# Adapter, attention, two feed-forward layers and a grid stencil per batch

A Trainium2 kernel in Tile, and a series of changes to it. Each change is traced through the code, then its result is given.

The kernel takes each batch through an adapter with a routed expert, attention with a feed-forward network, an expert feed-forward network, and a stencil update over a grid. `phase_a1` runs the first layer in `front` and the query, key and value projections in `back`. Operands there are split into float32r high and low parts, so that three matmuls form a product, and results are parked in DRAM tiles. `launch` interleaves Python generators through `run`: attention of the next batch is issued among the matmuls of `layer1`, and `layer3` of the previous batch among those of `layer2`. The tensor engine fills PSUM banks by tag, the scalar and vector engines empty them, the sync engine issues the DMAs, and the framework's dependency tracking places the semaphores. In `layer3` each partition holds four grid rows, neighbouring rows are shifted between partitions by DMA, and `beyond` extrapolates the outermost rows.

## The inputs

The reference program's inputs, by name, type and shape:

~~~text
x: float32 [8, 512, 512]
itok_B_0_15: int32 [8]
itok_B_34_63: int32 [8]
fside_Bx16xSxS_0: float32 [8, 16, 512, 512]
itok_B_0_7: int32 [8]
condB_dt: float32 [8]
mask_Bx1xSxS_bk0: bool [8, 1, 512, 512]
L0_cond_down_W: float32 [128, 512]
L0_cond_down_b: float32 [128]
L0_cond_up_W: float32 [512, 128]
L0_cond_up_b: float32 [512]
L0_cond_expert_W: float32 [16, 128, 128]
L0_cond_expert_b: float32 [16, 128]
L0_cond_domain_emb: float32 [16, 128]
L0_cond_ln_gamma: float32 [512]
L0_cond_ln_beta: float32 [512]
L1_cond_W_ada: float32 [512, 1024]
L1_cond_b_ada: float32 [1024]
L1_cond_Wq: float32 [512, 512]
L1_cond_bq: float32 [512]
L1_cond_Wk: float32 [512, 512]
L1_cond_bk: float32 [512]
L1_cond_Wv: float32 [512, 512]
L1_cond_bv: float32 [512]
L1_cond_Wo: float32 [512, 512]
L1_cond_bo: float32 [512]
L1_cond_W1: float32 [512, 2048]
L1_cond_b1: float32 [2048]
L1_cond_W2: float32 [2048, 512]
L1_cond_b2: float32 [512]
L1_cond_g2: float32 [512]
L1_cond_beta2: float32 [512]
L2_cond_Wi: float32 [8, 512, 2048]
L2_cond_bi: float32 [8, 2048]
L2_cond_Wo: float32 [8, 2048, 512]
L2_cond_bo: float32 [8, 512]
L2_cond_gamma: float32 [8, 512]
L2_cond_beta: float32 [8, 512]
L3_cond_A_grid: float32 [2, 512, 512]
L3_cond_B_grid: float32 [3, 512, 512]
~~~

## The kernel

This version passes the check below.

~~~python
import math
from contextlib import ExitStack
from itertools import chain
import numpy as np
import concourse.bass as bass
import concourse.tile as tile
from concourse import mybir
from concourse.bass import ds
from concourse.masks import make_identity
from concourse._compat import with_exitstack
F32 = mybir.dt.float32
BF = mybir.dt.bfloat16
FR = mybir.dt.float32r
I32 = mybir.dt.int32
U8 = mybir.dt.uint8
AF = mybir.ActivationFunctionType
ALU = mybir.AluOpType
PSUM = bass.MemoryType.PSUM
DRAM = bass.MemoryType.DRAM
P = 128
S = 512
D = 512
KC = D // P
H = 16
HD = 32
A = 128
NE0 = 16
NE2 = 8
FF = 2048
NF = FF // P
MASKED = -1.0e30
ORDER = mybir.DependencyInfo(mybir.DependencyClass.NoSync, mybir.DependencyReason.DATA)
JW = P + 2
EV = 4
LAG = 2
BEHIND = 2
AHEAD = 3
STEPS = [0, 0, 49, 48, 48, 48, 48, 32]
LO1, LO2 = "vv", "gg"
def run(main, *others):
    for n, _ in enumerate(main):
        for start, every, g in others:
            if n >= start and (n - start) % every == 0:
                next(g, None)
    for _, _, g in others:
        for _ in g:
            pass
class K:
    def __init__(self, tc, ins, outs, nb):
        self.tc, self.nc, self.i, self.o, self.nb = tc, tc.nc, ins, outs, nb
    def split(self, hi, lo, src, hi_eng="v", lo_eng="v"):
        nc = self.nc
        if hi_eng == "v":
            nc.vector.tensor_copy(hi, src)
        else:
            nc.scalar.activation(hi, src, AF.Copy)
        eng = nc.vector if lo_eng == "v" else nc.gpsimd
        return eng.tensor_tensor(lo, src, hi.bitcast(F32), ALU.subtract)
    def mm3(self, ps, terms, start=True, stop=True):
        n = len(terms)
        for t, (lh, ll, rh, rl) in enumerate(terms):
            mm = self.nc.tensor.matmul
            mm(ps, lh, rh, start=start and t == 0, stop=False)
            mm(ps, lh, rl, start=False, stop=False)
            mm(ps, ll, rh, start=False, stop=stop and t == n - 1)
    def setup(self, cp):
        nc, tc, i, nb = self.nc, self.tc, self.i, self.nb
        self.ident = cp.tile([P, P], F32, name="ident")
        make_identity(nc, self.ident)
        self.mhalf = cp.tile([P, KC], F32, name="mhalf")
        nc.gpsimd.memset(self.mhalf, -0.5)
        self.cols = cp.tile([P, i["cols"].shape[1]], F32, name="cols")
        nc.sync.dma_start(self.cols, i["cols"])
        c = self.cols
        self.c_downb, self.c_bada = c[:, 0:1], c[:, 1:9]
        self.c_bq, self.c_bk, self.c_bv, self.c_bo = c[:, 9:13], c[:, 13:17], c[:, 17:21], c[:, 21:25]
        self.c_b1, self.c_b2, self.c_g2, self.c_beta2 = c[:, 25:41], c[:, 41:45], c[:, 45:49], c[:, 49:53]
        ti = cp.tile([P, 3, nb], I32, name="ti")
        for n, k in enumerate(("tok0", "tok1", "tok2")):
            nc.sync.dma_start(ti[:, n, :], i[k].unsqueeze(0).to_broadcast([P, nb]))
        tf = cp.tile([P, 3, nb], F32, name="tf")
        nc.vector.tensor_copy(tf, ti)
        w = cp.tile([P, 4, nb], F32, name="tw")
        self.valid = cp.tile([P, nb], F32, name="valid")
        self.invalid = cp.tile([P, nb], F32, name="invalid")
        nc.vector.tensor_scalar(w[:, 0, :], tf[:, 0, :], 0.0, None, ALU.is_ge)
        nc.vector.tensor_scalar(w[:, 1, :], tf[:, 0, :], float(NE0), None, ALU.is_lt)
        nc.vector.tensor_tensor(self.valid, w[:, 0, :], w[:, 1, :], ALU.mult)
        nc.vector.tensor_scalar(self.invalid, self.valid, -1.0, 1.0, ALU.mult, ALU.add)
        self.idx = cp.tile([P, 2, nb], I32, name="idx")
        nc.vector.tensor_scalar(w[:, 2, :], tf[:, 0, :], 0.0, float(NE0 - 1), ALU.max, ALU.min)
        nc.vector.tensor_copy(self.idx[:, 0, :], w[:, 2, :])
        nc.vector.tensor_scalar(w[:, 3, :], tf[:, 2, :], 0.0, float(NE2), ALU.is_lt, ALU.mult)
        nc.vector.tensor_tensor(w[:, 3, :], w[:, 3, :], tf[:, 2, :], ALU.add)
        nc.vector.tensor_scalar(w[:, 3, :], w[:, 3, :], 0.0, float(NE2 - 1), ALU.max, ALU.min)
        nc.vector.tensor_copy(self.idx[:, 1, :], w[:, 3, :])
        dt = cp.tile([P, nb], F32, name="dt")
        nc.sync.dma_start(dt, i["dt"].unsqueeze(0).to_broadcast([P, nb]))
        self.b1s = cp.tile([P, NF], F32, name="b1s")
        nc.vector.tensor_scalar(self.b1s, self.c_b1, 0.851, None, ALU.mult)
        self.hdt = cp.tile([P, nb], F32, name="hdt")
        nc.vector.tensor_scalar(self.hdt, dt, 0.5, None, ALU.mult)
        self.tf = tf
        self.ada = cp.tile([P, 8, nb], F32, name="ada")
    def embed(self, sp, pp):
        nc, i, nb = self.nc, self.i, self.nb
        t = self.tf[:, 1, :]
        wada = []
        for n in range(2):
            w = sp.tile([P, KC, D], F32, tag="wst", bufs=2, name=f"wada{n}")
            nc.sync.dma_start(w, i["w_ada"][:, n * D : (n + 1) * D].rearrange("(c p) n -> p c n", p=P))
            wada.append(w)
        freq = sp.tile([P, 2], F32, name="freq")
        nc.sync.dma_start(freq, i["freq"])
        q = sp.tile([P, 4, nb], F32, name="q")
        qh = sp.tile([P, nb], FR, name="qh")
        v = nc.vector
        v.tensor_scalar(q[:, 0, :], t, 0.01, None, ALU.mult)
        v.tensor_copy(qh, q[:, 0, :])
        v.tensor_tensor(q[:, 1, :], q[:, 0, :], qh.bitcast(F32), ALU.subtract)
        v.scalar_tensor_tensor(q[:, 2, :], qh.bitcast(F32), -100.0, t, ALU.mult, ALU.add)
        v.scalar_tensor_tensor(q[:, 2, :], q[:, 1, :], -100.0, q[:, 2, :], ALU.mult, ALU.add)
        v.scalar_tensor_tensor(q[:, 3, :], q[:, 2, :], 0.01, q[:, 0, :], ALU.mult, ALU.add)
        v.tensor_scalar(q[:, 3, :], q[:, 3, :], 4000.0, None, ALU.mult)
        e = sp.tile([P, KC, nb], F32, name="e")
        k = sp.tile([P, KC, nb], F32, name="k")
        r = sp.tile([P, KC, nb], F32, name="r")
        for cc in range(KC):
            v.tensor_scalar(e[:, cc, :], q[:, 3, :], freq[:, cc % 2 : cc % 2 + 1], None, ALU.mult)
        big = 12582912.0
        for hf, quarter in ((0, 0.0), (1, 0.25)):
            sl = slice(2 * hf, 2 * hf + 2)
            v.tensor_scalar(k[:, sl, :], e[:, sl, :], float(np.float32(1.0 / (2.0 * math.pi))), quarter, ALU.mult, ALU.add)
        v.tensor_scalar(k, k, big, None, ALU.add)
        v.tensor_scalar(k, k, big, None, ALU.subtract)
        p1 = 6.28125
        p2 = float(np.float32(math.floor((2.0 * math.pi - p1) * 2.0**22) / 2.0**22))
        p3 = float(np.float32(2.0 * math.pi - p1 - p2))
        v.scalar_tensor_tensor(r, k, -p1, e, ALU.mult, ALU.add)
        v.scalar_tensor_tensor(r, k, -p2, r, ALU.mult, ALU.add)
        v.scalar_tensor_tensor(r, k, -p3, r, ALU.mult, ALU.add)
        v.tensor_scalar(r[:, 2:4, :], r[:, 2:4, :], math.pi / 2.0, None, ALU.add)
        pi = float(np.nextafter(np.float32(math.pi), np.float32(0)))
        v.tensor_scalar(r, r, -pi, pi, ALU.max, ALU.min)
        em = sp.tile([P, KC, nb], F32, name="em")
        nc.scalar.activation(em, r, AF.Sin)
        nc.scalar.activation(em, em, AF.Silu)
        for m in range(8):
            ps = pp.tile([P, nb], F32, tag="ps", bufs=3, name=f"ada{m}")
            for kc in range(KC):
                nc.tensor.matmul(ps, wada[m // 4][:, kc, m % 4 * P : (m % 4 + 1) * P], em[:, kc, :], start=kc == 0, stop=kc == KC - 1)
            v.tensor_scalar(self.ada[:, m, :], ps, self.c_bada[:, m : m + 1], None, ALU.add)
        v.tensor_scalar(self.ada[:, 0:4, :], self.ada[:, 0:4, :], 1.0, None, ALU.add)
    def setup_grids(self):
        nc, i = self.nc, self.i
        g, sp = nc.gpsimd, self.sp
        self.grid = []
        self.edge_d = [[[self.dp.tile([1, 8 * P], F32, name=f"edge{n}{jc}{e}") for e in range(2)] for jc in range(4)] for n in range(2)]
        for jc in range(4):
            t = []
            for n, tag in enumerate(("u", "ym", "yp", "vv", "lg")):
                t.append(sp.tile([P, 4, JW], F32, tag=tag, bufs=1, name=f"gin{jc}_{n}"))
                nc.sync.dma_start(t[n], i["grids"][jc][:, n])
            b2, b0, a0, b1, a1 = t
            o = sp.tile([P, 6, 4, JW], F32, tag="gr", bufs=1, name=f"gout{jc}")
            g.tensor_scalar(o[:, 0], b2, 0.5, 0.0, ALU.mult, ALU.add)
            g.tensor_tensor(o[:, 1], b0, a0, ALU.subtract)
            g.tensor_tensor(o[:, 2], b0, a0, ALU.add)
            g.tensor_tensor(o[:, 3], b1, a1, ALU.subtract)
            g.tensor_tensor(o[:, 4], b1, a1, ALU.add)
            g.tensor_tensor(o[:, 5], b0, b1, ALU.add)
            g.tensor_scalar(o[:, 5], o[:, 5], -2.0, 0.0, ALU.mult, ALU.add)
            d = self.dp.tile([P, 6, 4, JW], F32, name=f"grid{jc}")
            nc.sync.dma_start(d, o)
            self.grid.append(d)
            yield
    def rstd(self, pool, mv, eps, name):
        nc = self.nc
        n = mv.shape[1]
        ve = pool.tile([P, n], F32, tag="ve", name=f"ve_{name}")
        nc.vector.tensor_scalar(ve, mv[:, :, 1], eps, None, ALU.add)
        rs = pool.tile([P, n], F32, tag="rs", name=f"rs_{name}")
        nc.gpsimd.tensor_tensor(rs, ve, self.mhalf[:, 0:n], ALU.pow)
        return rs
    def phase_a1(self, kp):
        nc, tc, i, nb, dp = self.nc, self.tc, self.i, self.nb, self.dp
        v, s, g, pe, sy = nc.vector, nc.scalar, nc.gpsimd, nc.tensor, nc.sync
        self.x1_d, self.qk_d, self.v_d = [], [], []
        with ExitStack() as es:
            sp = es.enter_context(tc.tile_pool(name="a1", bufs=1))
            pp = es.enter_context(tc.tile_pool(name="a1ps", bufs=1, space=PSUM))
            def weight(wp, name, src, shape, scale=None):
                st = sp.tile([P, 4, D], F32, tag="wst", bufs=2, name=f"st_{name}")
                view = st if len(shape) == 3 and shape[1] == 4 and shape[2] == D else None
                if view is None:
                    n = shape[1] * (shape[2] if len(shape) == 3 else 1)
                    view = st.rearrange("p a b -> p (a b)")[:, 0:n]
                    if len(shape) == 3:
                        view = view.rearrange("p (a b) -> p a b", a=shape[1])
                sy.dma_start(view, src)
                if scale is not None:
                    v.tensor_scalar(view, view, scale, None, ALU.mult)
                hi = wp.tile(shape, FR, name=f"{name}h")
                lo = wp.tile(shape, FR, name=f"{name}l")
                self.split(hi, lo, view, "s", "v")
                return hi, lo
            dnh, dnl = weight(sp, "dn", i["downT"].rearrange("(c p) a -> p c a", p=P), [P, KC, A])
            uph, upl = weight(sp, "up", i["upT"], [P, D])
            qs = 1.0 / math.sqrt(HD)
            upb = sp.tile([P, D], F32, name="upb")
            sy.dma_start(upb, i["upb"].unsqueeze(0).to_broadcast([P, D]))
            gb = sp.tile([P, D], F32, name="gb")
            sy.dma_start(gb, i["ln0g"].unsqueeze(0).to_broadcast([P, D]))
            bb = sp.tile([P, D], F32, name="bb")
            sy.dma_start(bb, i["ln0b"].unsqueeze(0).to_broadcast([P, D]))
            bqs = kp.tile([P, KC], F32, name="bqs")
            v.tensor_scalar(bqs, self.c_bq, qs, None, ALU.mult)
            W = {}
            def front(b):
                xT = sp.tile([P, KC, S], F32, tag="xT", bufs=1, name=f"xT{b}")
                sy.dma_start(xT, i["xT"][b].rearrange("(c p) t -> p c t", p=P))
                xh = sp.tile([P, KC, S], FR, tag="xh", bufs=1, name=f"xh{b}")
                xl = sp.tile([P, KC, S], FR, tag="xl", bufs=1, name=f"xl{b}")
                for kc in range(KC):
                    self.split(xh[:, kc, :], xl[:, kc, :], xT[:, kc, :], "s", "v" if kc % 2 else "g")
                we = sp.tile([P, A], F32, tag="we", bufs=2, name=f"we{b}")
                ec = sp.tile([P, 2], F32, tag="ec", bufs=2, name=f"ec{b}")
                r = sy.value_load(self.idx[0:1, 0, b : b + 1], min_val=0, max_val=NE0 - 1)
                sy.dma_start(we, i["exW"][ds(r, 1)].rearrange("e p n -> p (e n)"))
                sy.dma_start(ec, i["exb"][ds(r, 1)].rearrange("e p n -> p (e n)"))
                t0 = sp.tile([P, A], F32, tag="wi", bufs=1, name=f"wi{b}")
                v.tensor_scalar(t0, self.ident, self.invalid[:, b : b + 1], None, ALU.mult)
                v.scalar_tensor_tensor(we, we, self.valid[:, b : b + 1], t0, ALU.mult, ALU.add)
                eb = sp.tile([P, 1], F32, tag="eb", bufs=2, name=f"eb{b}")
                v.scalar_tensor_tensor(eb, ec[:, 0:1], self.valid[:, b : b + 1], ec[:, 1:2], ALU.mult, ALU.add)
                weh = sp.tile([P, A], FR, tag="weh", bufs=2, name=f"weh{b}")
                wel = sp.tile([P, A], FR, tag="wel", bufs=2, name=f"wel{b}")
                self.split(weh, wel, we)
                ps = pp.tile([P, S], F32, tag="ps", bufs=3, name=f"dn{b}")
                self.mm3(ps, [(dnh[:, kc], dnl[:, kc], xh[:, kc], xl[:, kc]) for kc in range(KC)])
                h = sp.tile([P, S], F32, tag="h", bufs=2, name=f"h{b}")
                s.activation(h, ps, AF.Gelu, bias=self.c_downb)
                hh = sp.tile([P, S], FR, tag="hh", bufs=2, name=f"hh{b}")
                hl = sp.tile([P, S], FR, tag="hl", bufs=2, name=f"hl{b}")
                self.split(hh, hl, h)
                ps = pp.tile([P, S], F32, tag="ps", bufs=3, name=f"ex{b}")
                self.mm3(ps, [(weh, wel, hh, hl)])
                eh = sp.tile([P, S], FR, tag="hh", bufs=2, name=f"eh{b}")
                el = sp.tile([P, S], FR, tag="hl", bufs=2, name=f"el{b}")
                s.activation(eh, ps, AF.Identity, bias=eb)
                v.scalar_tensor_tensor(el, ps, eb, eh.bitcast(F32), ALU.add, ALU.subtract)
                xn = sp.tile([P, 4, D], F32, tag="xn", bufs=2, name=f"xn{b}")
                sy.dma_start(xn, i["x"][b].rearrange("(t p) d -> p t d", p=P))
                st = sp.tile([P, 4, 6], F32, tag="st", bufs=2, name=f"st{b}")
                mv = sp.tile([P, 4, 2], F32, tag="mv", bufs=2, name=f"mv{b}")
                for t in range(4):
                    g.tensor_tensor(xn[:, t, :], xn[:, t, :], upb, ALU.add)
                    ps = pp.tile([P, S], F32, tag="ps", bufs=3, name=f"up{b}_{t}")
                    tk = slice(t * P, (t + 1) * P)
                    self.mm3(ps, [(eh[:, tk], el[:, tk], uph, upl)])
                    v.tensor_tensor(xn[:, t, :], ps, xn[:, t, :], ALU.add)
                    v.bn_stats(st[:, t, :], xn[:, t, :])
                    v.bn_aggr(mv[:, t, :], st[:, t, :])
                rs = self.rstd(sp, mv, 1e-5, f"a{b}")
                st1 = sp.tile([P, 4, 6], F32, tag="st", bufs=2, name=f"st1{b}")
                mv1 = sp.tile([P, 4, 2], F32, tag="mv", bufs=2, name=f"mv1{b}")
                for t in range(4):
                    z = xn[:, t, :]
                    v.scalar_tensor_tensor(z, z, mv[:, t, 0:1], gb, ALU.subtract, ALU.mult)
                    v.scalar_tensor_tensor(z, z, rs[:, t : t + 1], bb, ALU.mult, ALU.add)
                    v.bn_stats(st1[:, t, :], z)
                    v.bn_aggr(mv1[:, t, :], st1[:, t, :])
                if b == 0:
                    self.embed(sp, pp)
                rs1 = self.rstd(sp, mv1, 1e-5, f"b{b}")
                nm1 = sp.tile([P, 4], F32, tag="nm1", bufs=2, name=f"nm1{b}")
                v.scalar_tensor_tensor(nm1, mv1[:, :, 0], -1.0, rs1, ALU.mult, ALU.mult)
                for t in range(4):
                    z = xn[:, t, :]
                    g.tensor_scalar(z, z, rs1[:, t : t + 1], nm1[:, t : t + 1], ALU.mult, ALU.add)
                x1h = kp.tile([P, KC, S], FR, tag="x1h", bufs=AHEAD, name=f"x1h{b}")
                x1l = kp.tile([P, KC, S], FR, tag="x1l", bufs=AHEAD, name=f"x1l{b}")
                x1_d = dp.tile([P, KC, S], F32, name=f"x1_d{b}")
                for dc in range(KC):
                    pt = pp.tile([P, S], F32, tag="tr", bufs=2, name=f"tr{b}_{dc}")
                    for t in range(4):
                        pe.transpose(pt[:, t * P : (t + 1) * P], xn[:, t, dc * P : (dc + 1) * P], self.ident)
                    x1 = sp.tile([P, S], F32, tag="x1", bufs=2, name=f"x1{b}_{dc}")
                    s.activation(x1, pt, AF.Identity, bias=self.ada[:, 4 + dc, b : b + 1], scale=self.ada[:, dc, b : b + 1])
                    self.split(x1h[:, dc, :], x1l[:, dc, :], x1)
                    sy.dma_start(x1_d[:, dc, :], x1)
                self.x1_d.append(x1_d)
                made[b] = x1h, x1l
            self.bqs, self.W, made = bqs, {}, {}
            banks = [lambda name: pp.tile([P, S], F32, tag="kq", bufs=3, name=name)]
            bank = lambda name: banks[-1](name)
            backs = chain.from_iterable(self.back(b, made.pop(b), kp, bank) for b in range(nb))
            for b in range(nb):
                with tc.high_priority(1000):
                    front(b)
                if b == 0:
                    for n in "qkv":
                        src = i[f"w{n}"].rearrange("(c p) n -> p c n", p=P)
                        self.W[n] = weight(kp, f"w{n}", src, [P, KC, D], qs if n == "q" else None)
                for _ in range(STEPS[b]):
                    next(backs)
            banks.append(self.side_bank)
            return backs
    def back(self, b, x1, kp, bank):
        nc, dp = self.nc, self.dp
        v, s, sy = nc.vector, nc.scalar, nc.sync
        x1h, x1l = x1
        qk_d = dp.tile([H, 3, HD, 2, S], F32, name=f"qk_d{b}")
        for n, (w, bias) in enumerate((("q", self.bqs), ("k", self.c_bk))):
            wh, wl = self.W[w]
            for m in range(KC):
                cs = slice(m * P, (m + 1) * P)
                for kc in range(KC):
                    yield
                    if kc == 0:
                        ps = bank(f"{w}{b}_{m}")
                    self.mm3(ps, [(wh[:, kc, cs], wl[:, kc, cs], x1h[:, kc], x1l[:, kc])], kc == 0, kc == KC - 1)
                ph = kp.tile([P, S], FR, tag="ph", bufs=2, name=f"{w}h{b}_{m}")
                pl = kp.tile([P, S], FR, tag="pl", bufs=2, name=f"{w}l{b}_{m}")
                s.activation(ph, ps, AF.Identity, bias=bias[:, m : m + 1])
                v.scalar_tensor_tensor(pl, ps, bias[:, m : m + 1], ph.bitcast(F32), ALU.add, ALU.subtract)
                for j, part in enumerate((ph, ph, pl) if n == 0 else (ph, pl, ph)):
                    sy.dma_start(qk_d[4 * m : 4 * m + 4, j, :, n], part.bitcast(F32))
        self.qk_d.append(qk_d)
        v_d = dp.tile([P, 4, D], F32, name=f"v_d{b}")
        wh, wl = self.W["v"]
        for t in range(4):
            tk = slice(t * P, (t + 1) * P)
            for kc in range(KC):
                yield
                if kc == 0:
                    ps = bank(f"v{b}_{t}")
                self.mm3(ps, [(x1h[:, kc, tk], x1l[:, kc, tk], wh[:, kc], wl[:, kc])], kc == 0, kc == KC - 1)
            vt = kp.tile([P, D], F32, tag="vt", bufs=2, name=f"vt{b}_{t}")
            s.activation(vt, ps, AF.Copy)
            sy.dma_start(v_d[:, t, :], vt)
        self.v_d.append(v_d)
    def launch(self):
        nb, tc = self.nb, self.tc
        self.n_ev = self.n_bank = self.n_side = self.n_pair = 0
        self.acc = self.last_func = None
        none = iter(())
        manual = lambda es: es.enter_context(tc.manual_schedule(engines={mybir.EngineType.PE}))
        with ExitStack() as es:
            with ExitStack() as before:
                kp = before.enter_context(tc.tile_pool(name="kp", bufs=1, side="right"))
                backs = self.phase_a1(kp)
                self.ap = es.enter_context(tc.tile_pool(name="at", bufs=1, reuse_waits="tile"))
                self.pp = es.enter_context(tc.tile_pool(name="mps", bufs=1, space=PSUM, reuse_waits="tile"))
                manual(es)
                run(backs, (0, 1, self.attention(0)))
            self.sp = es.enter_context(tc.tile_pool(name="m", bufs=1, side="right", reuse_waits="tile"))
            run(self.project(0))
            run(self.enter1(0))
            leave = none
            for b in range(nb):
                more = b + 1 < nb
                run(
                    self.layer1(b),
                    (0, 1, self.attention(b + 1) if more else none),
                    (12, 8, leave),
                    (16, 24, none if b else self.setup_grids()),
                )
                self.leave1(b)
                run(self.project(b + 1) if more else none)
                run(
                    self.layer2(b),
                    (8, 6, self.enter1(b + 1) if more else none),
                    (16, 8, self.layer3(b - 1) if b else none),
                )
                leave = self.leave2(b)
                next(leave)
            run(leave)
            run(self.layer3(nb - 1))
    def side_bank(self, name):
        self.n_side += 1
        return self.pp.tile([P, S], F32, tag=f"acc{self.n_side % 2}", bufs=1, name=name)
    def bank(self, shape, name):
        self.n_bank += 1
        n = self.n_bank % 6
        tag = "s" if self.acc is not None or n < 3 else ("acc2", "acc3", "h")[n - 3]
        return self.pp.tile(shape, F32, tag=tag, bufs=3 if tag == "s" else 1, name=name)
    def op_pair(self, name):
        self.n_pair += 1
        pool = self.ap if self.n_pair % 2 else self.sp
        return [pool.tile([P, KC, S], FR, tag=f"x{t}", bufs=1, name=f"{name}{t}") for t in "hl"]
    def attention(self, b):
        after = self.last_func
        nc, i, sp, pp = self.nc, self.i, self.ap, self.pp
        v, s, g, pe, sy = nc.vector, nc.scalar, nc.gpsimd, nc.tensor, nc.sync
        mk = sp.tile([P, 4, S], U8, tag="mk", bufs=1, name=f"mk{b}")
        sy.dma_start(mk, i["mask"][b].rearrange("(c p) k -> p c k", p=P))
        mn = sp.tile([P, 4, S], BF, tag="mn", bufs=1, name=f"mn{b}")
        g.tensor_scalar(mn, mk, MASKED, 0.0, ALU.mult, ALU.add)
        ch, cl = self.ctx = self.op_pair(f"ctx{b}")
        tiles = [(m, hf, h, c) for m in range(KC) for hf in range(2) for h in range(4) for c in range(2)]
        vts, qks, group = {}, {}, {}
        def scores(m, hf, h, c):
            nonlocal after, fs
            if (hf, h, c) == (0, 0, 0):
                vt = vts[m] = sp.tile([P, 4, P], F32, tag="vt", bufs=2, name=f"vt{b}_{m}")
                sy.dma_start(vt, self.v_d[b][:, :, m * P : (m + 1) * P])
            if (hf, c) == (0, 0):
                t = qks[m, h] = sp.tile([96, 2, S], FR, tag="qk", bufs=5, name=f"qk{b}_{m}_{h}")
                sy.dma_start(t.bitcast(F32), self.qk_d[b][4 * m + h].rearrange("j d n t -> (j d) n t"))
            if (h, c) == (0, 0):
                group[m, hf] = (
                    sp.tile([P, 4, 2], F32, tag="nmx", bufs=2, name=f"nmx{b}_{m}_{hf}"),
                    sp.tile([P, 2, 4], F32, tag="sm", bufs=3, name=f"sm{b}_{m}_{hf}"),
                    [],
                )
            nmx, sm, pts = group[m, hf]
            if c == 0:
                pts.append(sp.tile([P, 4, 256], F32, tag="pT", bufs=6, name=f"pT{b}_{m}_{hf}_{h}"))
                fs = sp.tile([P, 2, S], F32, tag="fs", bufs=2, name=f"fs{b}_{m}_{h}_{hf}")
                fsrc = i["fside"][b, 4 * m + h, hf * 256 : (hf + 1) * 256]
                sy.dma_start(fs, fsrc.rearrange("(c p) k -> p c k", p=P))
            qc = 2 * hf + c
            nm = f"{b}_{m}_{h}_{qc}"
            t = qks[m, h]
            g.tensor_tensor(fs[:, c, :], fs[:, c, :], mn[:, qc, :], ALU.add)
            ps = self.bank([P, S], f"sc{nm}")
            pe.matmul(ps, t[:, 0, qc * P : (qc + 1) * P], t[:, 1, :], start=True, stop=True)
            sb = sp.tile([P, S], F32, tag="sb", bufs=2, name=f"sb{nm}")
            v.tensor_tensor_reduce(sb, ps, fs[:, c, :], -1.0, 3.0e38, ALU.add, ALU.min, nmx[:, h, c : c + 1])
            pr = sp.tile([P, S], F32, tag="pr", bufs=BEHIND + 1, name=f"pr{nm}")
            ex = s.activation(pr, sb, AF.Exp, bias=nmx[:, h, c : c + 1], scale=-1.0, accum_out=sm[:, c, h : h + 1])
            if after is not None:
                self.tc.add_manual_dep(ex.ins, after.ins.name, ORDER, reason="one table after the other")
                after = None
            return pr
        def transposed(pr, m, hf, h, c):
            pt = self.bank([P, 4, P], f"pt{b}_{m}_{hf}_{h}_{c}")
            for kc in range(4):
                pe.transpose(pt[:, kc, :], pr[:, kc * P : (kc + 1) * P], self.ident)
            dst = group[m, hf][2][h][:, :, c * P : (c + 1) * P]
            if self.n_ev % EV == EV - 1:
                v.tensor_copy(dst, pt)
            else:
                s.activation(dst, pt, AF.Copy)
            self.n_ev += 1
        def weighted(m, hf):
            nm = f"{b}_{m}_{hf}"
            _, sm, pts = group.pop((m, hf))
            av = self.bank([P, 256], f"av{nm}")
            for kc in range(4):
                for h in range(4):
                    hs = slice(h * HD, (h + 1) * HD)
                    pe.matmul(av[hs, :], vts[m][:, kc, hs], pts[h][:, kc, :], start=kc == 0, stop=kc == 3)
            ri = sp.tile([P, 2, 4], F32, tag="ri", bufs=2, name=f"ri{nm}")
            v.reciprocal(ri, sm)
            rb = sp.tile([P, 2, 4, HD], F32, tag="rb", bufs=1, name=f"rb{nm}")
            v.tensor_copy(rb, ri.unsqueeze(3).to_broadcast([P, 2, 4, HD]))
            pR = self.bank([P, 2, P], f"pR{nm}")
            for c in range(2):
                pe.transpose(pR[:, c, :], rb[:, c].rearrange("p h d -> p (h d)"), self.ident)
            R = sp.tile([P, 256], F32, tag="R", bufs=1, name=f"R{nm}")
            s.activation(R, pR.rearrange("p c q -> p (c q)"), AF.Copy)
            ct = sp.tile([P, 256], F32, tag="ct", bufs=1, name=f"ct{nm}")
            v.tensor_tensor(ct, av, R, ALU.mult)
            qs = slice(hf * 256, (hf + 1) * 256)
            bv = self.c_bv[:, m : m + 1]
            s.activation(ch[:, m, qs], ct, AF.Identity, bias=bv)
            v.scalar_tensor_tensor(cl[:, m, qs], ct, bv, ch[:, m, qs].bitcast(F32), ALU.add, ALU.subtract)
        fs, waiting = None, []
        for n, tl in enumerate(tiles):
            waiting.append((scores(*tl), *tl))
            yield
            if len(waiting) > BEHIND:
                transposed(*waiting.pop(0))
            if n % 8 == 3 and n > 8:
                weighted(*tiles[n - 8][:2])
            yield
        for tl in waiting:
            transposed(*tl)
            yield
        weighted(*tiles[-1][:2])
        yield
    def stream(self, name, src, lo="gg"):
        sp = self.sp
        out = []
        for k in range(2):
            wt = sp.tile([P, 512], F32, tag=f"wt{k}", bufs=2, name=f"wt{name}_{k}")
            self.nc.sync.dma_start(wt, src[:, 512 * k : 512 * (k + 1)])
            wh = sp.tile([P, 512], FR, tag=f"wh{k}", bufs=2, name=f"wh{name}_{k}")
            wl = sp.tile([P, 512], FR, tag=f"wl{k}", bufs=2, name=f"wl{name}_{k}")
            self.split(wh, wl, wt, "s", lo[k])
            out.append((wh, wl))
        return out
    def norm(self, b, src, cols, eps):
        nc, sp, pp = self.nc, self.sp, self.pp
        zt = sp.tile([P, 4, D], F32, tag="zt", bufs=2, name=f"zt{b}_{eps}")
        st = sp.tile([P, 4, 6], F32, tag="st", bufs=2, name=f"st{b}_{eps}")
        mv = sp.tile([P, 4, 2], F32, tag="mv", bufs=2, name=f"mv{b}_{eps}")
        for t in range(4):
            pt = self.bank([P, S], f"nt{b}_{eps}_{t}")
            for dc in range(KC):
                nc.tensor.transpose(pt[:, dc * P : (dc + 1) * P], src[:, dc, cols(t)], self.ident)
            nc.scalar.activation(zt[:, t, :], pt, AF.Copy)
            nc.vector.bn_stats(st[:, t, :], zt[:, t, :])
            nc.vector.bn_aggr(mv[:, t, :], st[:, t, :])
            yield
        return zt, mv, self.rstd(sp, mv, eps, f"m{b}_{eps}")
    def project(self, b):
        nc, sp, pp = self.nc, self.sp, self.pp
        v, sy = nc.vector, nc.sync
        ch, cl = self.ctx
        x2 = sp.tile([P, KC, S], F32, tag="x2", bufs=1, name=f"x2_{b}")
        for dc in range(KC):
            if dc % 2 == 0:
                w = self.stream(f"o{b}_{dc}", self.i["wo"][dc // 2])
            wh, wl = w[dc % 2]
            x1 = sp.tile([P, S], F32, tag="ht", bufs=2, name=f"x1r{b}_{dc}")
            sy.dma_start(x1, self.x1_d[b][:, dc, :])
            ps = self.bank([P, S], f"wo{b}_{dc}")
            self.mm3(ps, [(wh[:, kc * P : (kc + 1) * P], wl[:, kc * P : (kc + 1) * P], ch[:, kc], cl[:, kc]) for kc in range(KC)])
            v.scalar_tensor_tensor(x2[:, dc, :], ps, self.c_bo[:, dc : dc + 1], x1, ALU.add, ALU.add)
            yield
        self.x2 = x2
    def enter1(self, b):
        nc, sp, pp, x2 = self.nc, self.sp, self.pp, self.x2
        v, s, pe = nc.vector, nc.scalar, nc.tensor
        zt, mv, rs = yield from self.norm(b, x2, lambda t: slice(t * P, (t + 1) * P), 1e-5)
        for _ in range(LAG):
            yield
        hh, hl = self.op_pair(f"h{b}")
        for t in range(4):
            z = zt[:, t, :]
            v.tensor_scalar(z, z, mv[:, t, 0:1], rs[:, t : t + 1], ALU.subtract, ALU.mult)
        for dc in range(KC):
            pt = self.bank([P, S], f"hT{b}_{dc}")
            for t in range(4):
                pe.transpose(pt[:, t * P : (t + 1) * P], zt[:, t, dc * P : (dc + 1) * P], self.ident)
            ht = sp.tile([P, S], F32, tag="ht", bufs=2, name=f"ht{b}_{dc}")
            s.activation(ht, pt, AF.Identity, bias=self.c_beta2[:, dc : dc + 1], scale=self.c_g2[:, dc : dc + 1])
            self.split(hh[:, dc, :], hl[:, dc, :], ht)
            yield
        self.entered = x2, hh, hl
    def ffn(self, nm, xh, xl, wsrc, bcols, func):
        nc, sp, pp = self.nc, self.sp, self.pp
        acc = self.acc = [pp.tile([P, S], F32, tag=f"acc{dc}", bufs=1, name=f"acc{nm}_{dc}") for dc in range(KC)]
        def second(f, w, gh, gl):
            wh, wl = w
            for dc in range(KC):
                cs = slice(dc * P, (dc + 1) * P)
                self.mm3(acc[dc], [(wh[:, cs], wl[:, cs], gh, gl)], f == 0, f == NF - 1)
                yield
        late = None
        for f in range(NF):
            (wh, wl), w2 = self.stream(f"{nm}_{f}", wsrc(f), LO1 if func is None else LO2)
            ps = pp.tile([P, S], F32, tag="h", bufs=1, name=f"h{nm}_{f}")
            for kc in range(KC):
                cs = slice(kc * P, (kc + 1) * P)
                self.mm3(ps, [(wh[:, cs], wl[:, cs], xh[:, kc], xl[:, kc])], kc == 0, kc == KC - 1)
                if kc < KC - 1:
                    yield
            gt = sp.tile([P, S], F32, tag="gt", bufs=1, name=f"g{nm}_{f}")
            bias = bcols[:, f : f + 1]
            if func is None:
                at = nc.scalar.activation(gt, ps, AF.Tanh, bias=self.b1s[:, f : f + 1], scale=0.851)
                nc.gpsimd.tensor_scalar(gt, gt, 0.5, 0.5, ALU.mult, ALU.add)
                nc.vector.scalar_tensor_tensor(gt, ps, bias, gt, ALU.add, ALU.mult)
            else:
                at = nc.scalar.activation(gt, ps, func, bias=bias)
            gh = sp.tile([P, S], FR, tag="gh", bufs=2, name=f"gh{nm}_{f}")
            gl = sp.tile([P, S], FR, tag="gl", bufs=2, name=f"gl{nm}_{f}")
            self.behind = self.split(gh, gl, gt)
            yield
            if late is not None:
                yield from second(*late)
            late = (f, w2, gh, gl)
        self.last_func = at
        yield from second(*late)
    def layer1(self, b):
        self.res, hh, hl = self.entered
        return self.ffn(f"1_{b}", hh, hl, lambda f: self.i["wf1"][f], self.c_b1, None)
    def leave1(self, b):
        sp, v = self.sp, self.nc.vector
        acc, x2 = self.acc, self.res
        xh, xl = self.op_pair(f"x3{b}")
        for dc in range(KC):
            x3 = sp.tile([P, S], F32, tag="ht", bufs=2, name=f"x3_{b}_{dc}")
            v.scalar_tensor_tensor(x3, acc[dc], self.c_b2[:, dc : dc + 1], x2[:, dc, :], ALU.add, ALU.add)
            self.split(xh[:, dc, :], xl[:, dc, :], x3)
        self.x3 = xh, xl
    def layer2(self, b):
        i, sp, sy = self.i, self.sp, self.nc.sync
        xh, xl = self.x3
        r = sy.value_load(self.idx[0:1, 1, b : b + 1], min_val=0, max_val=NE2 - 1)
        ec = sp.tile([P, NF + KC], F32, tag="ec", bufs=2, name=f"ec_{b}")
        sy.dma_start(ec, i["e2c"][ds(r, 1)].rearrange("e p n -> p (e n)"))
        self.e2 = r, ec
        return self.ffn(f"2_{b}", xh, xl, lambda f: i["wf2"][ds(r, 1), f].rearrange("e p n -> p (e n)"), ec, AF.Gelu)
    def leave2(self, b):
        nc, i, sp = self.nc, self.i, self.sp
        v, sy = nc.vector, nc.sync
        acc, (xh, xl), (r, ec) = self.acc, self.x3, self.e2
        rT = sp.tile([P, KC, S], F32, tag="zt", bufs=2, name=f"rT{b}")
        for dc in range(KC):
            bo = ec[:, NF + dc : NF + dc + 1]
            v.scalar_tensor_tensor(rT[:, dc, :], acc[dc], bo, xh[:, dc, :].bitcast(F32), ALU.add, ALU.add)
        for dc in range(KC):
            v.tensor_tensor(rT[:, dc, :], rT[:, dc, :], xl[:, dc, :].bitcast(F32), ALU.add)
        yield
        f, mv, rs = yield from self.norm(b, rT, lambda t: slice(t, None, 4), 1e-12)
        gb = []
        for n in range(2):
            t = sp.tile([P, D], F32, tag="ht", bufs=2, name=f"gb{b}_{n}")
            sy.dma_start(t, i["e2g"][ds(r, 1), n].to_broadcast([P, D]))
            gb.append(t)
        for t in range(4):
            z = f[:, t, :]
            v.scalar_tensor_tensor(z, z, mv[:, t, 0:1], gb[0], ALU.subtract, ALU.mult)
        for t in range(4):
            z = f[:, t, :]
            v.scalar_tensor_tensor(z, z, rs[:, t : t + 1], gb[1], ALU.mult, ALU.add)
        self.f = f
    def beyond(self, dst, Z, Y, sign, sl, shape, name):
        v = self.nc.vector
        w = [self.sp.tile(shape, F32, tag=f"by{n}", bufs=1, name=f"by{n}{name}") for n in range(2)]
        w, u = (x[sl] for x in w)
        tt, stt = v.tensor_tensor, v.scalar_tensor_tensor
        tt(w, Z(0), Y(0), ALU.add)
        tt(w, w, Z(2), ALU.add)
        tt(w, w, Y(2), ALU.add)
        stt(w, w, 4.0, Z(3), ALU.mult, ALU.subtract)
        tt(w, w, Y(3), ALU.subtract)
        stt(w, Z(1), -6.0, w, ALU.mult, ALU.add)
        stt(w, Y(1), -6.0, w, ALU.mult, ALU.add)
        tt(u, Z(0), Y(0), ALU.subtract)
        tt(u, u, Z(1), ALU.subtract)
        tt(u, u, Y(1), ALU.add)
        stt(u, u, 3.0, Z(2), ALU.mult, ALU.add)
        tt(u, u, Y(2), ALU.subtract)
        stt(w, u, float(sign), w, ALU.mult, ALU.add)
        v.tensor_scalar(dst, w, 0.5, None, ALU.mult)
    def layer3(self, b):
        nc, sp, f = self.nc, self.sp, self.f
        v, g, sy = nc.vector, nc.gpsimd, nc.sync
        tile_ = lambda shape, tag, jc, bufs=1: sp.tile(shape, F32, tag=tag, bufs=bufs, name=f"{tag}{b}_{jc}")
        for jc in range(4):
            c0 = jc * P
            gr = tile_([P, 6, 4, JW], "gr", jc)
            sy.dma_start(gr, self.grid[jc])
            l0, l1 = (1 if jc == 0 else 0), (JW - 1 if jc == 3 else JW)
            fw = f[:, :, c0 - 1 + l0 : c0 - 1 + l1]
            fo = f[:, :, c0 : c0 + P]
            own = slice(1, JW - 1)
            u = tile_([P, 4, JW], "u", jc)
            at = v.tensor_tensor(u[:, :, l0:l1], gr[:, 0, :, l0:l1], fw, ALU.mult)
            self.tc.add_manual_dep(at.ins, self.behind.ins.name, ORDER, reason="fills the second layer's time")
            for edge, o in ((0, 1), (JW - 1, -1)):
                if (edge == 0 and jc == 0) or (edge and jc == 3):
                    x = lambda k: u[:, :, edge + k * o : edge + k * o + 1]
                    v.tensor_tensor(x(0), x(1), x(2), ALU.subtract)
                    v.scalar_tensor_tensor(x(0), x(0), 3.0, x(3), ALU.mult, ALU.add)
            dd = tile_([P, 4, P], "dd", jc)
            v.tensor_tensor(dd, u[:, :, 2:JW], u[:, :, 0:P], ALU.subtract)
            vv = tile_([P, 10, P], "vv", jc)
            vm, vp = vv[:, 0:5], vv[:, 5:10]
            v.tensor_tensor(vp[:, 0:4], gr[:, 1, :, own], fo, ALU.mult)
            v.tensor_tensor(vp[:, 0:4], vp[:, 0:4], dd, ALU.add)
            v.tensor_tensor(vm[:, 1:5], gr[:, 2, :, own], fo, ALU.mult)
            v.tensor_tensor(vm[:, 1:5], vm[:, 1:5], dd, ALU.subtract)
            yield
            ed = tile_([16, 8, 16], "ed", jc, 2)
            for e in range(2):
                src = self.edge_d[b % 2][jc][e]
                sy.dma_start(src, vv[e * (P - 1) : e * (P - 1) + 1, 1:9].rearrange("o r c -> o (r c)"))
                src = src.rearrange("o (r w c) -> (o w) r c", c=16, r=8)
                sy.dma_start(ed[8 * e : 8 * e + 8], src[:, ::-1] if e else src)
            sy.dma_start(vm[1:P, 0, :], vm[0 : P - 1, 4, :])
            sy.dma_start(vp[0 : P - 1, 4, :], vp[1:P, 0, :])
            yield
            eo = tile_([16, 16], "eo", jc, 2)
            self.beyond(eo, lambda k: ed[:, k], lambda k: ed[:, 4 + k], 1, slice(0, 16), [16, 16], f"e{b}_{jc}")
            sy.dma_start(vm[0:1, 0, :].rearrange("o (w c) -> o w c", c=16), eo[0:8])
            sy.dma_start(vp[P - 1 : P, 4, :].rearrange("o (w c) -> o w c", c=16), eo[8:16])
            ym = tile_([P, 4, JW], "ym", jc)
            yp = tile_([P, 4, JW], "yp", jc)
            v.tensor_tensor(ym[:, :, 1:l1], gr[:, 3, :, 1:l1], f[:, :, c0 : c0 - 1 + l1], ALU.mult)
            v.tensor_tensor(yp[:, :, l0 : JW - 1], gr[:, 4, :, l0 : JW - 1], f[:, :, c0 - 1 + l0 : c0 + P], ALU.mult)
            al = (slice(None),)
            if jc == 0:
                c = lambda x: (lambda k: x[:, :, 1 + k])
                self.beyond(yp[:, :, 0], c(yp), c(ym), 1, al, [P, 4], f"f{b}")
            if jc == 3:
                c = lambda x: (lambda k: x[:, :, JW - 2 - k])
                self.beyond(ym[:, :, JW - 1], c(yp), c(ym), -1, al, [P, 4], f"r{b}")
            a = tile_([P, 4, P], "a", jc, 2)
            g.tensor_tensor(a, gr[:, 5, :, own], fo, ALU.mult)
            g.tensor_tensor(a, a, vp[:, 1:5], ALU.add)
            g.tensor_tensor(a, a, vm[:, 0:4], ALU.add)
            v.tensor_tensor(dd, ym[:, :, 2:JW], yp[:, :, 0:P], ALU.add)
            v.tensor_tensor(a, a, dd, ALU.add)
            v.scalar_tensor_tensor(a, a, self.hdt[:, b : b + 1], fo, ALU.mult, ALU.add)
            v.tensor_scalar(a, a, 0.0, None, ALU.max)
            sy.dma_start(self.o["out"][b].rearrange("(p i) d -> p i d", i=4)[:, :, c0 : c0 + P], a)
            yield
@with_exitstack
def tile_kernel(ctx: ExitStack, tc: tile.TileContext, ins, outs, nb):
    k = K(tc, ins, outs, nb)
    cp = ctx.enter_context(tc.tile_pool(name="const", bufs=1))
    k.dp = ctx.enter_context(tc.tile_pool(name="dram", bufs=1, space=DRAM))
    k.setup(cp)
    k.launch()
    return k
def _layout(n):
    c = np.ascontiguousarray
    col = lambda a: a.reshape(-1, P).T
    j = lambda *a: np.concatenate(a, axis=-1)
    w = lambda w1, w2: j(
        w1.reshape(w1.shape[:-2] + (KC, P, NF, P)).swapaxes(-4, -2).reshape(w1.shape[:-2] + (NF, P, KC * P)),
        w2.reshape(w2.shape[:-2] + (NF, P, D)),
    )
    half = D // 2
    freq = np.exp(np.arange(half, dtype=np.float32) * np.float32(-math.log(10000.0) / (half - 1))).astype(np.float32)
    e2 = lambda a: a.reshape(NE2, -1, P).swapaxes(1, 2)
    g = {k: np.asarray(a) for k, a in n.items()}
    L0 = lambda k: g["L0_cond_" + k]
    L1 = lambda k: g["L1_cond_" + k]
    L2 = lambda k: g["L2_cond_" + k]
    ag, bg = g["L3_cond_A_grid"], g["L3_cond_B_grid"]
    at = np.clip(np.arange(4)[:, None] * P - 1 + np.arange(JW)[None], 0, S - 1)
    grids = np.stack([bg[2], bg[0], ag[0], bg[1], ag[1]])[:, :, at].reshape(5, P, 4, 4, JW).transpose(3, 1, 0, 2, 4)
    out = {
        "x": g["x"],
        "xT": g["x"].swapaxes(1, 2),
        "tok0": g["itok_B_0_15"],
        "tok1": g["itok_B_34_63"],
        "tok2": g["itok_B_0_7"],
        "dt": g["condB_dt"],
        "fside": g["fside_Bx16xSxS_0"],
        "mask": g["mask_Bx1xSxS_bk0"][:, 0],
        "downT": L0("down_W").T,
        "upT": L0("up_W").T,
        "upb": L0("up_b"),
        "exW": L0("expert_W").swapaxes(1, 2),
        "exb": np.stack([L0("expert_b"), L0("domain_emb")], axis=-1),
        "ln0g": L0("ln_gamma"),
        "ln0b": L0("ln_beta"),
        "w_ada": L1("W_ada"),
        "wq": L1("Wq"),
        "wk": L1("Wk"),
        "wv": L1("Wv"),
        "wo": L1("Wo").reshape(KC, P, 2, 2, P).transpose(2, 1, 3, 0, 4).reshape(2, P, 1024),
        "wf1": w(L1("W1"), L1("W2")),
        "wf2": w(L2("Wi"), L2("Wo")),
        "e2c": j(e2(L2("bi")), e2(L2("bo"))),
        "e2g": np.stack([L2("gamma"), L2("beta")], axis=1),
        "cols": j(
            col(L0("down_b")), col(L1("b_ada")), col(L1("bq")), col(L1("bk")), col(L1("bv")), col(L1("bo")),
            col(L1("b1")), col(L1("b2")), col(L1("g2")), col(L1("beta2")),
        ),
        "freq": freq.reshape(2, P).T,
        "grids": grids,
    }
    return {k: c(a) for k, a in out.items()}
def kernel(**inputs):
    import concourse.bacc as bacc
    from concourse.bass_utils import run_bass_kernel_spmd as run
    nc = bacc.Bacc("TRN2", target_bir_lowering=False, num_devices=1)
    arrays = {f"in_{k}": a for k, a in _layout(inputs).items()}
    ins = {
        k[3:]: nc.dram_tensor(k, a.shape, mybir.dt.from_np(a.dtype), kind="ExternalInput").ap() for k, a in arrays.items()
    }
    shape = inputs["x"].shape
    outs = {"out": nc.dram_tensor("out", shape, F32, kind="ExternalOutput").ap()}
    with tile.TileContext(nc, schedule_with_timeline_sim=True) as tc:
        tile_kernel(tc, ins, outs, shape[0])
    r = run(nc, [arrays], core_ids=[0])
    return r.results[0]["out"]
~~~

## The check

Each version is built for the chip and then run in the instruction-level simulator with its race detector on. The run must end, and the outputs must be finite and agree with the reference within bounds. A version can fail by a data race (a PSUM bank conflict among them), a semaphore race, a deadlock, NaN or inf, wrong values, a read of memory that it has not written, or a refusal by the build. The simulator fills memory that was never written with NaN and refuses most reads of bytes that still belong to an earlier tile. Tile gives a tile its slot at its first write; tiles of one tag take their slots in the order in which the code first writes them, while other ready work may be reordered; a deadlock over slots is found when the kernel is built.

## Change 1, to the kernel above

~~~diff
--- before.py
+++ after.py
@@ -155,7 +155,7 @@
         nc, i = self.nc, self.i
         g, sp = nc.gpsimd, self.sp
         self.grid = []
-        self.edge_d = [[[self.dp.tile([1, 8 * P], F32, name=f"edge{n}{jc}{e}") for e in range(2)] for jc in range(4)] for n in range(2)]
+        self.edge_d = [[[self.dp.tile([1, 10 * P], F32, name=f"edge{n}{jc}{e}") for e in range(2)] for jc in range(4)] for n in range(2)]
         for jc in range(4):
             t = []
             for n, tag in enumerate(("u", "ym", "yp", "vv", "lg")):
@@ -661,8 +661,8 @@
                     v.scalar_tensor_tensor(x(0), x(0), 3.0, x(3), ALU.mult, ALU.add)
             dd = tile_([P, 4, P], "dd", jc)
             v.tensor_tensor(dd, u[:, :, 2:JW], u[:, :, 0:P], ALU.subtract)
-            vv = tile_([P, 10, P], "vv", jc)
-            vm, vp = vv[:, 0:5], vv[:, 5:10]
+            vv = tile_([P, 2, 5, P], "vv", jc)
+            vm, vp = vv[:, 0], vv[:, 1]
             v.tensor_tensor(vp[:, 0:4], gr[:, 1, :, own], fo, ALU.mult)
             v.tensor_tensor(vp[:, 0:4], vp[:, 0:4], dd, ALU.add)
             v.tensor_tensor(vm[:, 1:5], gr[:, 2, :, own], fo, ALU.mult)
@@ -671,9 +671,9 @@
             ed = tile_([16, 8, 16], "ed", jc, 2)
             for e in range(2):
                 src = self.edge_d[b % 2][jc][e]
-                sy.dma_start(src, vv[e * (P - 1) : e * (P - 1) + 1, 1:9].rearrange("o r c -> o (r c)"))
-                src = src.rearrange("o (r w c) -> (o w) r c", c=16, r=8)
-                sy.dma_start(ed[8 * e : 8 * e + 8], src[:, ::-1] if e else src)
+                sy.dma_start(src, vv[e * (P - 1) : e * (P - 1) + 1].rearrange("o n r c -> o (n r c)"))
+                src = src.rearrange("o (r w c) -> (o w) r c", c=16, r=10)
+                sy.dma_start(ed[8 * e : 8 * e + 8], src[:, 8:0:-1] if e else src[:, 1:9])
             sy.dma_start(vm[1:P, 0, :], vm[0 : P - 1, 4, :])
             sy.dma_start(vp[0 : P - 1, 4, :], vp[1:P, 0, :])
             yield
~~~

The change reshapes `vv` to `[P, 2, 5, P]`, enlarges `edge_d` to ten rows, and copies a partition's whole `vv` row out before selecting eight rows into `ed`. Two things are to be checked: whether every byte of `vv` that the copy to `edge_d` reads has been written by then, and whether `8:0:-1` and `1:9` give `ed` the row order `beyond` expects.

Four vector instructions write to `vv` before the copy; they cover `vp[:, 0:4]` and `vm[:, 1:5]`, eight of the ten rows. The other two are `vm` row 0, floats 0 to 127 of a partition, and `vp` row 4, floats 1152 to 1279. Their writers are the two shifting DMAs and the two DMAs from `eo`, all later in the code.

The new copy takes `vv[e * (P - 1) : e * (P - 1) + 1]` whole, all ten rows of partitions 0 and 127. In `layer3(0)` with `jc` 0 the slot of tag `vv` last held a `gin{jc}_{n}` tile of 520 floats. Row 0 still belongs to it, and floats 1152 onward lie past it, in right-side space, most of which `kp` held before pool `m` opened. The read meets bytes of earlier tiles.

`1:9` yields `vm` 1 to 4 then `vp` 0 to 3, and `8:0:-1` the reverse, which is the order `beyond` expects. Rows 0 and 9 never enter `ed`, so a chip would copy stale numbers to DRAM and ignore them; the simulator refuses the read.

Verdict: it reads memory that it has not written, or goes out of bounds.

Result: the version read memory that it had not written, or went out of bounds.

~~~text
RuntimeError: Attempt to read data for sbuf tensor vv0_0_10037 (id: 1823) accessed memory that's potentially conflicting with
  - wvh_395 (line 203, id: 75)
  - gin3_3_6264 (line 162, id: 1055)
~~~

## Change 2, to the kernel above

~~~diff
--- before.py
+++ after.py
@@ -661,26 +661,21 @@
                     v.scalar_tensor_tensor(x(0), x(0), 3.0, x(3), ALU.mult, ALU.add)
             dd = tile_([P, 4, P], "dd", jc)
             v.tensor_tensor(dd, u[:, :, 2:JW], u[:, :, 0:P], ALU.subtract)
-            vv = tile_([P, 10, P], "vv", jc)
-            vm, vp = vv[:, 0:5], vv[:, 5:10]
+            vp = tile_([P, 5, P], "vp", jc)
+            vm = tile_([P, 5, P], "vm", jc)
             v.tensor_tensor(vp[:, 0:4], gr[:, 1, :, own], fo, ALU.mult)
             v.tensor_tensor(vp[:, 0:4], vp[:, 0:4], dd, ALU.add)
             v.tensor_tensor(vm[:, 1:5], gr[:, 2, :, own], fo, ALU.mult)
             v.tensor_tensor(vm[:, 1:5], vm[:, 1:5], dd, ALU.subtract)
             yield
-            ed = tile_([16, 8, 16], "ed", jc, 2)
-            for e in range(2):
-                src = self.edge_d[b % 2][jc][e]
-                sy.dma_start(src, vv[e * (P - 1) : e * (P - 1) + 1, 1:9].rearrange("o r c -> o (r c)"))
-                src = src.rearrange("o (r w c) -> (o w) r c", c=16, r=8)
-                sy.dma_start(ed[8 * e : 8 * e + 8], src[:, ::-1] if e else src)
+            s0, s1 = slice(0, 1), slice(96, 128)
+            self.beyond(vm[s0, 0, :], lambda k: vm[s0, k + 1, :], lambda k: vp[s0, k, :], 1, s0, [P, P], f"t{b}_{jc}")
+            lg = tile_([P, P], "lg", jc)
+            self.beyond(lg[s1, :], lambda k: vm[s1, 4 - k, :], lambda k: vp[s1, 3 - k, :], -1, s1, [P, P], f"l{b}_{jc}")
             sy.dma_start(vm[1:P, 0, :], vm[0 : P - 1, 4, :])
             sy.dma_start(vp[0 : P - 1, 4, :], vp[1:P, 0, :])
-            yield
-            eo = tile_([16, 16], "eo", jc, 2)
-            self.beyond(eo, lambda k: ed[:, k], lambda k: ed[:, 4 + k], 1, slice(0, 16), [16, 16], f"e{b}_{jc}")
-            sy.dma_start(vm[0:1, 0, :].rearrange("o (w c) -> o w c", c=16), eo[0:8])
-            sy.dma_start(vp[P - 1 : P, 4, :].rearrange("o (w c) -> o w c", c=16), eo[8:16])
+            sy.dma_start(vp[P - 1 : P, 4, :], lg[P - 1 : P, :])
+            yield
             ym = tile_([P, 4, JW], "ym", jc)
             yp = tile_([P, 4, JW], "yp", jc)
             v.tensor_tensor(ym[:, :, 1:l1], gr[:, 3, :, 1:l1], f[:, :, c0 : c0 - 1 + l1], ALU.mult)
~~~

The change splits `vv` into tiles `vp` and `vm`, and computes the two edge rows with `beyond` directly on partition slices, through `lg`, instead of gathering them into `ed`. Two things are to be checked: whether sign -1 with the `vm` and `vp` arguments gives the last edge's former value, and whether `vp`, `vm` and the larger `by0`, `by1` fit in SBUF beside the remaining tags.

In `beyond`, `w` is a sum symmetric in `Z` and `Y`, while `u` becomes 3(Z0 - Y0 - Z1 + Y1) + Z2 - Y2, which changes sign when they are swapped. The old reversed strip gave Z(k) = `vp` row 3-k and Y(k) = `vm` row 4-k with sign 1. The new call swaps the two and passes -1, so the value is the same up to rounding. Its operands all start at partition 96, `lg[P - 1 : P, :]` supplies `vp` row 4 of partition 127, and the two shifts and the first `beyond` fill the remaining edge rows before `a` reads them.

Pool `m` now needs 2080 bytes per partition each for `vv` and `lg`, 2560 each for `vp` and `vm`, and 512 each for `by0` and `by1`. With its other tags it comes to about 115,500 bytes. Pool `at` takes 93,408, and `const` about 1,600 for eight batches. The sum stays under 211,000, and the Trainium skill's page "SBUF — State Buffer" leaves about 208 KiB, 212,992 bytes. Both places hold.

Verdict: it passes the check.

Result: the version passed the check.

## Change 3, on top of change 2

~~~diff
--- before.py
+++ after.py
@@ -668,14 +668,19 @@
             v.tensor_tensor(vm[:, 1:5], gr[:, 2, :, own], fo, ALU.mult)
             v.tensor_tensor(vm[:, 1:5], vm[:, 1:5], dd, ALU.subtract)
             yield
-            s0, s1 = slice(0, 1), slice(96, 128)
-            self.beyond(vm[s0, 0, :], lambda k: vm[s0, k + 1, :], lambda k: vp[s0, k, :], 1, s0, [P, P], f"t{b}_{jc}")
-            lg = tile_([P, P], "lg", jc)
-            self.beyond(lg[s1, :], lambda k: vm[s1, 4 - k, :], lambda k: vp[s1, 3 - k, :], -1, s1, [P, P], f"l{b}_{jc}")
+            ed = tile_([16, 2, 4, 16], "ed", jc, 2)
+            win = lambda x: x.rearrange("r (w c) -> w r c", c=16)
+            sy.dma_start(ed[0:8, 0], win(vm[0, 1:5, :]))
+            sy.dma_start(ed[0:8, 1], win(vp[0, 0:4, :]))
+            sy.dma_start(ed[8:16, 0], win(vp[P - 1, 3::-1, :]))
+            sy.dma_start(ed[8:16, 1], win(vm[P - 1, 4:0:-1, :]))
             sy.dma_start(vm[1:P, 0, :], vm[0 : P - 1, 4, :])
             sy.dma_start(vp[0 : P - 1, 4, :], vp[1:P, 0, :])
-            sy.dma_start(vp[P - 1 : P, 4, :], lg[P - 1 : P, :])
-            yield
+            yield
+            eo = tile_([16, 16], "eo", jc, 2)
+            self.beyond(eo, lambda k: ed[:, 0, k, :], lambda k: ed[:, 1, k, :], 1, slice(0, 16), [16, 16], f"e{b}_{jc}")
+            sy.dma_start(vm[0, 0, :].rearrange("(w c) -> w c", c=16), eo[0:8])
+            sy.dma_start(vp[P - 1, 4, :].rearrange("(w c) -> w c", c=16), eo[8:16])
             ym = tile_([P, 4, JW], "ym", jc)
             yp = tile_([P, 4, JW], "yp", jc)
             v.tensor_tensor(ym[:, :, 1:l1], gr[:, 3, :, 1:l1], f[:, :, c0 : c0 - 1 + l1], ALU.mult)
~~~

The change gathers the edge rows of `vm` and `vp` into a small `ed` by SBUF-to-SBUF DMAs, runs one `beyond` over sixteen partitions, and scatters `eo` back. Two things are to be checked: whether each DMA pattern on `vm` and `vp` keeps the partition as its leading dimension, and whether `ed` holds the last edge's rows in the order that sign 1 requires.

`vp` has shape `[P, 5, P]`, so one partition's row is 640 elements. The integer index in `vp[0, 0:4, :]` drops the partition dimension and leaves four rows of 128. `win` turns them into `w r c`: 8 steps of 16, 4 steps of 128, 16 steps of 1. Dim 0 of the source now steps 16 elements along one partition. The Trainium skill's page "DMA: Bandwidth & Descriptors" states that an SBUF-side DMA takes its partition from dim 0 only, and 16 is no multiple of 640. `sy.dma_start(ed[0:8, 1], win(vp[0, 0:4, :]))` cannot be expressed, and the build refuses it.

The three other gathers and both scatters from `eo` share the fault. The `vp` rows are finished two vector instructions before the `vm` rows, so this gather has its source ready ahead of `win(vm[0, 1:5, :])`.

In `ed[8:16]`, half 0 holds `vp` rows 3 to 0 and half 1 `vm` rows 4 to 1. Against the version it starts from, Z and Y are swapped and the sign is flipped, so the order is right.

Verdict: the build refuses it.

Result: the version was refused by the build.

~~~text
ValueError: I-10096: neuron-cc cannot compile the DMA traced at kernel.py:674. Its source access pattern on vp0_0_10037 is [[16, 8], [128, 4], [1, 16]] ([step, count] in elements, after Bass reshaped it to match the other side), starting at element 0. Dim 0 has a step of 16, but dim 0 on SB visits partitions, which are 640 elements apart in this tensor. To stay inside one partition, make that partition dim 0 with a count of 1 and put the steps in later dims, for example tile[p : p + 1, :].rearrange("o (a b) -> o a b", b=...). To visit several partitions, step a multiple of 640 elements, or issue one DMA for each step of dim 0.
  line 776, in kernel: r = run(nc, [arrays], core_ids=[0])
~~~
